# A change to a kernel

A Trainium2 kernel in raw Bass. Each change is traced through the code before it is run; then its result is given, and at the end why.

## The inputs

From the reference program:

~~~python
kernel_name = 'mk_flamingo_gated_d1_seqx_r4_3d3011'
~~~

The reference program's inputs, by name, type and shape:

~~~text
x: float32 [4, 512, 512]
ctx_1024: float32 [4, 512, 256]
g_xattn: float32 [1]
g_ffn: float32 [1]
L0_xattn_in_proj_w: float32 [512, 256]
L0_xattn_conv_w: float32 [512, 4]
L0_xattn_conv_b: float32 [512]
L0_xattn_x_proj_w: float32 [48, 512]
L0_xattn_dt_proj_w: float32 [512, 16]
L0_xattn_dt_proj_b: float32 [512]
L0_xattn_A_log: float32 [512, 16]
L0_xattn_D: float32 [512]
L0_ffn_Wr: float32 [32, 512]
L0_ffn_U: float32 [32, 512, 16]
L0_ffn_V: float32 [32, 16, 512]
L0_ffn_attr: float32 [32, 32]
L0_ffn_Wa: float32 [1, 32]
~~~

## The kernel

This version passes the check below. Parts that the changes do not touch are left out, as marked.

~~~python
from contextlib import ExitStack
import concourse.bass as bass
from concourse import mybir
ALU = mybir.AluOpType
ACT = mybir.ActivationFunctionType
F32 = mybir.dt.float32
I32 = mybir.dt.int32
U32 = mybir.dt.uint32
P = 128
Q = 4
EPS = 1e-5
GATE_EPS = 1e-8
RING = 12
DECAYS = 3
BANKS = 3
U_RING = 6
POOL_SETS = [[2, 5], [2, 4, 6], [2, 4, 6], [1, 3, 5, 7]]
def flamingo(nc, x, ctx_t, g_xattn, g_ffn, in_w_t, conv_w, conv_b, x_w_t, dt_w_t, dt_b, a_log, d_skip,
             router_t, u_w, v_w, attr_t, attr_w, out):
    B, L, E = x.shape
# ... lines 21 to 23 left out
    NS = a_log.shape[1]
# ... lines 25 to 29 left out
    PAIRS = NS // 2
    TILES = B * Q
    BLOCKS = B * Q
    H = L // 2
    PHASE = [(b, k, 0, L) for b in range(B - 1) for k in range(Q)]
    PHASE += [(B - 1, k, c0, H) for c0 in (0, H) for k in range(Q)]
    F = len(PHASE)
    LAST = F - 1
    SPLIT = Q * (B - 1)
    EARLY = TILES - 2
    assert L == E == Q * P and S * R == Q * P and TAPS == 4 and NS == 16
    def rows_ready(T):
        return Q * (T // Q + 1) if T < EARLY else F
    def pool_pairs(b):
        return POOL_SETS[b]
    def pe_pairs(b):
        return [p for p in range(PAIRS) if p not in POOL_SETS[b]]
    def by_act(b, p):
# ... lines 48 to 56 stand in the diff
    def position(tile):
        return NS * tile[0] + tile[1]
    def first_phase(b):
        return PHASE.index((b, 0, 0, L if b + 1 < B else H))
    STATS = {}
    for T in range(EARLY):
        STATS.setdefault(rows_ready(T) + (0, 0, 1, 2)[T % Q] if rows_ready(T) < F else rows_ready(T), []).append(T)
    TURN = {}
    def pass_through(kind, i):
        TURN[kind, i] = len(TURN)
    pass_through("b", 0)
    pass_through("du", 0)
    for f in range(F):
# ... lines 70 to 75 left out
        if f < LAST:
            pass_through("du", f + 1)
        if Q <= f < EARLY + Q:
# ... lines 79 to 82 left out
    with ExitStack() as ctx:
# ... lines 84 to 87 left out
        def sem(name):
            return ctx.enter_context(nc.semaphore(name))
# ... lines 90 to 96 left out
        a_neg = sb("a_neg", [P, Q, NS])
# ... lines 98 to 108 left out
        gx = sb("gx", [P, 1])
        gf = sb("gf", [P, 1])
# ... lines 111 to 118 left out
        dbu = sb("dbu", [P, 2, 2, L])
        skipped = sb("skipped", [P, L])
        c_bc = sb("c_bc", [P, NS, L])
        delta = sb("delta", [P, 2, L])
        du = sb("du", [P, L])
# ... lines 124 to 155 left out
        p_s = [psum(f"p_s{i}", [P, L]) for i in range(BANKS)]
# ... lines 157 to 164 left out
        s_second = sem("prepare_weights_loaded")
        s_w = sem("weights_loaded")
# ... lines 167 to 170 left out
        s_bbc = [sem(f"b_broadcast{i}") for i in range(PAIRS)]
        s_cbc = [sem(f"c_broadcast{i}") for i in range(PAIRS)]
# ... lines 173 to 175 left out
        ac_k = sem("act_constants")
# ... lines 177 to 180 left out
        pe_turn = sem("pe_turned")
# ... lines 182 to 199 left out
        ac_out = sem("act_out")
        ve_tap = sem("dve_taps")
# ... lines 202 to 207 stand in the diff
        ve_fs = sem("dve_residual_statistics")
        ve_top = sem("dve_top")
        ve_g = sem("dve_gates")
        ve_hug = sem("dve_gated_hu")
        po_diag = sem("pool_diagonals")
        po_dbu = sem("pool_dbu")
        po_du = sem("pool_du")
# ... lines 215 to 218 left out
        bank_open = [p_s[0], p_s[1], p_s[2], p_v, p_f]
# ... lines 220 to 225 left out
        def h_of(T):
            return h[:, :] if T < EARLY else close_place(T, 0)
        def ht_of(T):
            return h_t[:, :, :] if T < EARLY else close_place(T, 1).rearrange("p (k m) -> p k m", m=P)
        def hug_of(T):
            return hug[:, :] if T < EARLY else close_place(T, 2)
        def hugt_of(T):
            return hug_t[:, :, :] if T < EARLY else close_place(T, 3).rearrange("p (k m) -> p k m", m=P)
        def ot_of(T):
            return ot[:, :] if T < EARLY else state[:, T % Q, :]
        p_y_rows = p_y[:, :, :].rearrange("p t m -> p (t m)")
        v_close = {14: p_v, 15: p_f}
        hu_close = {14: p_pr, 15: p_s[0]}
        sc_close = {14: p_s[1], 15: p_y_rows}
        turn_close = {15: p_s[2]}
        def v_bank(T):
            return v_close.get(T, p_v)
        def hu_bank(T):
            return hu_close.get(T, p_f)
        def sc_bank(T):
            return sc_close.get(T, p_f)
# ... lines 247 to 254 left out
        def diagonals_of(p):
            return pair_b[:, p, :].rearrange("p (n t m) -> p n t m", n=2, m=P)
# ... lines 257 to 266 stand in the diff
            def load_ctx(b):
                eng.dma_start(cx[:, :, :], ctx_t[b].rearrange("(k p) l -> p k l", p=P)).then_inc(s_cx, 16)
            def load_x(b, k):
                eng.dma_start(xs[:, b % 2, k, :], x[b, k * P:(k + 1) * P, :]).then_inc(s_x[b % 2][k], 16)
            def store_bc(b):
                eng.wait_ge(ac_xd, b + 1)
                eng.dma_start(bc_rows[b * 2 * NS:(b + 1) * 2 * NS, :], xd[BROW:BROW + 2 * NS, :]).then_inc(s_cst, 16)
                eng.wait_ge(s_cst, 16 * (b + 1))
            def broadcast(b, row, dest):
                rows = bc_rows[b * 2 * NS + row:b * 2 * NS + row + 2, :].rearrange("a l -> (a l)")
                return eng.dma_start(dest.rearrange("p a l -> p (a l)"), rows.partition_broadcast(P))
            def broadcast_b(b, p):
                if b:
                    before = first_phase(b) - 1
                    if p in pool_pairs(b - 1):
                        eng.wait_ge(po_dbu, by_pool[before, p] + 1)
                    else:
                        eng.wait_ge(pe_dbu, by_pe[before, 2 * p + 1] + 1)
                broadcast(b, 2 * p, rows_of_b(p)).then_inc(s_bbc[p], 16)
            def broadcast_c(b, p):
                if b:
                    eng.wait_ge(po_cs, PAIRS * (Q * b - 1) + p + 1)
                broadcast(b, NS + 2 * p, c_bc[:, 2 * p:2 * p + 2, :]).then_inc(s_cbc[p], 16)
# ... lines 290 to 297 left out
            with nc.allow_non_contiguous_dma(reason="one number for each channel"):
                eng.dma_start(cb[:, :], conv_b.rearrange("(c p) -> p c", p=P)).then_inc(s_conv, 16)
                eng.dma_start(dsk[:, :], d_skip.rearrange("(c p) -> p c", p=P)).then_inc(s_second, 16)
            by_channel = x_w_t.rearrange("(c p) k -> p c k", p=P)
            eng.dma_start(w_small[:, :, 0:DR], by_channel[:, :, 0:DR]).then_inc(s_second, 16)
            eng.dma_start(w_small[:, :, BROW:], by_channel[:, :, DR:]).then_inc(s_second, 16)
            eng.dma_start(w_dt[0:DR, :], dt_w_t).then_inc(s_second, 16)
            eng.dma_start(w_dt[DR:DR + 1, :], dt_b.rearrange("(a e) -> a e", a=1)).then_inc(s_second, 16)
            eng.dma_start(a_neg[:, :, :], a_log.rearrange("(c p) n -> p c n", p=P)).then_inc(s_second, 16)
            eng.dma_start(at_sb, attr_t).then_inc(s_w, 16)
            eng.dma_start(router[:, :, :], router_t.rearrange("(c p) s -> p c s", p=P)).then_inc(s_w, 16)
            with nc.allow_non_contiguous_dma(reason="one number for each partition"):
# ... lines 310 to 331 stand in the diff
                turning = k == Q - 1 and b + 1 < B
                if k == 3 and b + 2 < B:
                    eng.wait_ge(pe_in, Q * (b + 2))
                    load_ctx(b + 2)
                if turning:
                    store_bc(b + 1)
                    broadcast_c(b + 1, 0)
                    broadcast_b(b + 1, pool_pairs(b + 1)[0])
                    broadcast_c(b + 1, 1)
                    broadcast_b(b + 1, pool_pairs(b + 1)[1])
                if f >= 6:
                    store_out(f - 6)
                if turning:
                    broadcast_c(b + 1, 2)
                    broadcast_c(b + 1, 3)
                    for p in pool_pairs(b + 1)[2:]:
                        broadcast_b(b + 1, p)
                if k == 0 and b and b + 1 < B:
                    eng.wait_ge(ve_x2, 2 * Q * b)
                    for j in range(Q):
                        load_x(b + 1, j)
                if turning:
                    for p in range(4, PAIRS):
                        broadcast_c(b + 1, p)
            for T in range(EARLY, TILES):
# ... lines 357 to 359 left out
        def _(eng):
# ... lines 361 to 371 left out
                              pattern=[[0, 1]], channel_multiplier=1).then_inc(po_k, 1)
            def diagonals(b, i):
# ... lines 374 to 380 stand in the diff
                    if p in pool_pairs(b - 1):
                        eng.wait_ge(po_dbu, by_pool[before, p] + 1)
                    else:
                        eng.wait_ge(pe_dbu, by_pe[before, 2 * p + 1] + 1)
                rows = b_t[:, 2 * p:2 * p + 2, :].rearrange("p n t -> p (n t)")
                eng.affine_select(out=diagonals_of(p).rearrange("p n t m -> p (n t) m"),
                                  in_=rows.unsqueeze(2).to_broadcast([P, 2 * Q, P]),
                                  compare_op=ALU.is_equal, fill=0.0, base=0, pattern=[[0, 2 * Q], [-1, P]],
                                  channel_multiplier=1).then_inc(po_diag, 1)
# ... lines 390 to 398 stand in the diff
                b, k, c0, w = PHASE[f]
                i = by_pool[f, p]
                if k == 0 and c0 == 0:
                    eng.wait_ge(s_bbc[p], 16 * broadcasts_of_b(b, p))
# ... lines 403 to 410 stand in the diff
                b, k, c0, w = PHASE[f]
                g = NS * f + 2 * p
                eng.wait_ge(ve_scan, g + 2)
# ... lines 414 to 416 left out
                if c0 + w < L:
                    eng.tensor_copy(carry[:, k, 2 * p:2 * p + 2], pair[:, :, w - 1]).then_inc(po_carry, 1)
                    eng.wait_ge(po_carry, PAIRS * (f - SPLIT) + p + 1)
                eng.tensor_tensor(pair, pair, c_bc[:, 2 * p:2 * p + 2, c0:c0 + w], ALU.mult).then_inc(po_cs, 1)
            def scale_of_z(b):
                eng.wait_ge(ve_zs, 2 * Q * (b + 1))
                if b >= 2:
                    eng.wait_ge(ac_z, 2 * Q * (b - 1))
                eng.tensor_tensor(zv[:, 0, :], zmv[:, :, 1], eps_c[:, :], ALU.add).then_inc(po_zs, 1)
                eng.wait_ge(po_zs, ZOPS * b + 1)
                eng.tensor_tensor(zv[:, 1, :], zv[:, 0, :], minus_half[:, :], ALU.pow).then_inc(po_zs, 1)
                eng.wait_ge(po_zs, ZOPS * b + 2)
                eng.tensor_tensor(zr[:, b % 2, 0, :], zv[:, 1, :], half[:, :], ALU.mult).then_inc(po_zs, 1)
                eng.tensor_tensor(zv[:, 0, :], zv[:, 1, :], minus_half[:, :], ALU.mult).then_inc(po_zs, 1)
                eng.wait_ge(po_zs, ZOPS * b + 4)
                eng.tensor_tensor(zr[:, b % 2, 1, :], zmv[:, :, 0], zv[:, 0, :], ALU.mult).then_inc(po_zs, 1)
                eng.wait_ge(po_zs, ZOPS * b + 5)
                eng.wait_ge(ac_k, 2)
                eng.tensor_scalar(zr[:, b % 2, 2:4, :], zr[:, b % 2, 0:2, :], gx[:, :], None, ALU.mult).then_inc(po_zs, 1)
            def scale_of_f(T):
                i = T % Q
                eng.wait_ge(ve_fs, FOPS * T + 3)
                if T >= Q:
                    eng.wait_ge(ac_h, T - Q + 1)
# ... lines 441 to 451 stand in the diff
                pairs = pool_pairs(b)
                turning = k == Q - 1 and b + 1 < B
# ... lines 454 to 459 stand in the diff
                    times_b(f, pairs[1])
                if turned:
                    for i in range(3, len(pe_pairs(b)) - 1):
                        diagonals(b, i)
                for T in STATS.get(f - 1, [])[1:]:
                    scale_of_f(T)
# ... lines 466 to 468 left out
                if turned:
                    diagonals(b, len(pe_pairs(b)) - 1)
# ... lines 471 to 474 left out
                if early_u and not many:
                    times_u(f + 1)
# ... lines 477 to 479 left out
                if f < LAST and not (early_u and not many):
                    times_u(f + 1)
                times_c(f, 4)
                if f < LAST and PHASE[f + 1][0] == b and not many:
# ... lines 484 to 499 stand in the diff
                times_c(f, 7)
            for T in range(EARLY, TILES):
                scale_of_f(T)
        @block.tensor
        def _(eng):
            def in_projection(q):
                b, e = q // Q, q % Q
                eng.wait_ge(s_cx, 16 * (b + 1))
                if q == 1:
                    eng.wait_ge(s_rest, 16)
                if q >= 5:
                    eng.wait_ge(ve_dl, q - 3)
                for k in range(KD):
                    mm = eng.matmul(conv_bank(q)[:, :], w_in[:, k, e * P:(e + 1) * P], cx[:, k, :],
# ... lines 514 to 521 stand in the diff
                    mm.then_inc(pe_xd, 1)
            def dt_projection(f):
                b, e, c0, w = PHASE[f]
# ... lines 525 to 530 stand in the diff
            def bank_free(kind, i):
                if kind in ("h", "hug") and i in turn_close:
                    if kind == "hug":
                        eng.wait_ge(ac_turn, TURN["h", i] + 1)
                    else:
                        eng.wait_ge(ve_scan, NS * F)
                elif kind == "hug" and i == EARLY:
                    eng.wait_ge(ac_turn, TURN["h", i] + 1)
                elif TURN[kind, i]:
                    eng.wait_ge(ac_turn, TURN[kind, i])
            def turn_b(b):
                eng.wait_ge(ac_xd, b + 1)
                bank_free("b", b)
                for t in range(Q):
                    mm = eng.transpose(p_tr[:, t, 0:NS], xd[BROW:BROW + NS, t * P:(t + 1) * P],
                                       ident[BROW:BROW + NS, BROW:BROW + NS])
                mm.then_inc(pe_turn, 1)
            def turn(kind, i, source, blocks=Q):
                bank_free(kind, i)
                for k in range(blocks):
# ... lines 551 to 557 stand in the diff
                turn("sz", f, zh[:, :], PHASE[f][3] // P)
            def turn_h(T):
                eng.wait_ge(ac_h, T + 1)
                turn("h", T, h_of(T))
            def turn_gated(T):
                eng.wait_ge(ve_hug, T + 1)
                turn("hug", T, hug_of(T))
# ... lines 565 to 573 stand in the diff
                    eng.wait_ge(po_diag, DIAGONALS.index((b, n // 2)) + 1)
                if g >= BANKS:
                    eng.wait_ge(ve_scan, g - BANKS + 1)
                for t in range(w // P):
                    mm = eng.matmul(p_s[g % BANKS][:, t * P:(t + 1) * P], du_t[:, f % 2, t, :], diagonals_of(n // 2)[:, n % 2, c0 // P + t, :],
                                    start=(t == 0), stop=(t == w // P - 1))
                mm.then_inc(pe_dbu, 1)
            def skip(f):
# ... lines 582 to 584 left out
                else:
                    eng.wait_ge(ac_k, 4)
# ... lines 587 to 590 left out
            def add_y(f, n):
                eng.wait_ge(po_cs, PAIRS * f + n // 2 + 1)
                blocks = PHASE[f][3] // P
                for t in range(blocks):
                    mm = eng.matmul(p_y[:, t, :], slot(NS * f + n)[:, t * P:(t + 1) * P], ident[:, :], is_transpose=True,
                                    start=False, stop=(n == NS - 1 and t == blocks - 1))
                mm.then_inc(pe_y, 1)
            def scores(T):
                eng.wait_ge(ac_turn, TURN["h", T] + 1)
                if T and T < EARLY:
                    eng.wait_ge(ve_hug, T)
                if T == EARLY:
                    eng.wait_ge(ve_scan, NS * F)
                if T > EARLY:
                    eng.wait_ge(ve_x2, 2 * F)
# ... lines 606 to 608 left out
            def times_u_weights(T, blocks):
                if 0 in blocks:
                    if T < EARLY:
                        eng.wait_ge(ve_g, GOPS * (T + 1))
                    else:
                        eng.wait_ge(ve_hug, EARLY)
# ... lines 615 to 618 left out
            def times_v(T, blocks):
                if 0 in blocks:
                    eng.wait_ge(ac_pre, T + 1)
                    eng.wait_ge(ac_turn, TURN["hug", T] + 1)
                for k in blocks:
                    mm = eng.matmul(v_bank(T)[:, :], hugt_of(T)[:, k, :], v_sb[:, k, :], start=False, stop=(k == Q - 1),
                                    skip_group_check=True)
# ... lines 626 to 638 stand in the diff
                turning = k == Q - 1 and b + 1 < B
                tail = f - 6
                mid = f - 5 if f - 5 < EARLY else -1
# ... lines 642 to 648 stand in the diff
                    if n == 11:
                        skip(f)
                    for m in HELD.get(n, []):
                        add_y(f, m)
                    if n == 1:
                        if f == 0:
                            eng.wait_ge(s_w, 16 * 5)
                            eng.wait_ge(ve_k, 3)
# ... lines 657 to 662 stand in the diff
                        if f:
                            turn_sz(f - 1)
                        if mid >= 0:
                            scores(mid)
# ... lines 667 to 679 left out
                    if n == 8 and mid >= 0:
                        times_u_weights(mid, [0, 1])
                    if n == 9 and f + 5 < BLOCKS:
                        in_projection(f + 5)
                    if n == 10 and mid >= 0:
                        times_u_weights(mid, [2])
                    if n == 12 and mid >= 0:
# ... lines 687 to 693 stand in the diff
            for n in range(9, NS):
                add_y(LAST, n)
            turn_h(14)
            scores(14)
            turn_h(15)
# ... lines 699 to 706 left out
        def _(eng):
            def conv_first(q):
                eng.wait_ge(pe_in, q + 1)
                if q >= 5:
                    eng.wait_ge(ve_dl, q - 3)
                eng.activation(conv_v(q), conv_bank(q)[:, :], ACT.Identity, bias=cb[:, q % Q:q % Q + 1],
                               scale=cw[:, q % Q, TAPS - 1:TAPS]).then_inc(ac_cv, 1)
            def tanh_v(q):
                eng.wait_ge(ve_tap, 3 * q + 3)
                eng.activation(conv_bank(q)[:, :], conv_v(q), ACT.Tanh).then_inc(ac_th, 1)
            def copy_small(b):
                eng.wait_ge(pe_xd, b + 1)
                if b:
                    eng.wait_ge(pe_dt, Q * b)
                    eng.wait_ge(s_cst, 16 * b)
                    eng.wait_ge(pe_turn, TURN["b", b - 1] + 1)
                eng.activation(xd[:, :], p_pr[0:BROW + 2 * NS, :], ACT.Identity, bias=one_row[:, :]).then_inc(ac_xd, 1)
            def softplus(f, part):
                w = PHASE[f][3]
                sp = vsp[:, 0:w]
                if part == 0:
# ... lines 728 to 733 stand in the diff
                    eng.wait_ge(ac_sp, 3 * f + 1)
                    eng.activation(sp, sp, ACT.Exp, scale=-1.0).then_inc(ac_sp, 1)
# ... lines 736 to 738 left out
            def copy_turn(kind, i, dest):
                eng.wait_ge(pe_turn, TURN[kind, i] + 1)
                blocks = PHASE[i][3] // P if kind in ("du", "sz") else Q
                bank = turn_bank(kind, i)
                eng.activation(dest, bank[:, :, 0:NS] if kind == "b" else bank[:, 0:blocks, :], ACT.Copy).then_inc(ac_turn, 1)
            def copy_b(b):
                if b:
                    if b > 1:
                        eng.wait_ge(ac_diag, 2 * Q * (b - 1))
                    eng.wait_ge(po_diag, DIAGONALS.index((b, pe_pairs(b)[0])))
                copy_turn("b", b, b_t[:, :, :].rearrange("p n t -> p t n"))
            def copy_du(f):
                if f >= 2:
                    eng.wait_ge(pe_dbu, by_pe[f - 2, PE_LAST[f - 2]] + 1)
                copy_turn("du", f, du_t[:, f % 2, 0:PHASE[f][3] // P, :])
            def diagonals(b, part):
                p = pe_pairs(b)[-1]
                n = 2 * p + part // 2
                if part == 0:
                    before = first_phase(b) - 1
                    eng.wait_ge(ac_turn, TURN["b", b] + 1)
                    if p in pool_pairs(b - 1):
                        eng.wait_ge(po_dbu, by_pool[before, p] + 1)
                    else:
                        eng.wait_ge(pe_dbu, by_pe[before, 2 * p + 1] + 1)
                for t in range(part % 2 * 2, part % 2 * 2 + 2):
                    eng.activation(diagonals_of(p)[:, n % 2, t, :], ident[:, :], ACT.Copy,
                                   scale=b_t[:, n, t:t + 1]).then_inc(ac_diag, 1)
            def decay(f, n):
                b, k, c0, w = PHASE[f]
# ... lines 769 to 775 stand in the diff
                else:
                    i = by_pe[f, n]
                    if i >= DECAYS:
                        eng.wait_ge(ve_scan, position(PE_TILES[i - DECAYS]) + 1)
                    to = da[:, i % DECAYS, 0:w]
                eng.activation(to, delta[:, f % 2, 0:w], ACT.Exp, scale=a_neg[:, k, n:n + 1]).then_inc(ac_da, 1)
# ... lines 782 to 787 left out
            def z_part(f, part):
                b, k, c0, w = PHASE[f]
                source = xs[:, b % 2, k, c0:c0 + w]
                if part == 0:
                    eng.wait_ge(po_zs, ZOPS * (b + 1))
                    eng.wait_ge(s_x[b % 2][k], 16 * (b // 2 + 1))
                    if f:
                        eng.wait_ge(pe_turn, TURN["sz", f - 1] + 1)
                    eng.activation(zh[:, 0:w], source, ACT.Identity, bias=zr[:, b % 2, 3, k:k + 1],
                                   scale=zr[:, b % 2, 2, k:k + 1]).then_inc(ac_z, 1)
                else:
                    if f >= 6:
                        eng.wait_ge(ac_out, f - 5)
                    eng.activation(p_v[:, 0:w], source, ACT.Tanh, bias=zr[:, b % 2, 1, k:k + 1],
# ... lines 802 to 806 left out
            def normed(T):
                eng.wait_ge(po_fs, 2 * T + 2)
                if T and T < EARLY:
                    eng.wait_ge(pe_turn, TURN["h", T - 1] + 1)
                if T == EARLY:
                    eng.wait_ge(po_cs, PAIRS * F)
                eng.activation(h_of(T), x2_of(T), ACT.Identity, bias=fr[:, T % Q, 1:2],
                               scale=fr[:, T % Q, 0:1]).then_inc(ac_h, 1)
            def place_residual(T):
                if T < EARLY:
                    eng.wait_ge(ve_sz, T + 6)
                else:
                    eng.wait_ge(ve_x2, 2 * F)
                eng.activation(v_bank(T)[:, :], x2_of(T), ACT.Copy).then_inc(ac_pre, 1)
            def copy_h(T):
                if T and T < EARLY:
                    eng.wait_ge(pe_hu, T)
                copy_turn("h", T, ht_of(T))
            def exp_scores(T):
# ... lines 826 to 828 left out
                eng.activation(sc_bank(T)[:, S:2 * S], sc_bank(T)[:, 0:S], ACT.Exp, bias=nmx[:, T % Q:T % Q + 1],
                               accum_out=z_sum[:, T % Q:T % Q + 1]).then_inc(ac_e, 1)
            def copy_gated(T):
                if T and T < EARLY:
                    eng.wait_ge(pe_v, T)
                copy_turn("hug", T, hugt_of(T))
            def copy_out(T):
                eng.wait_ge(pe_v, T + 1)
                if T and T < EARLY:
                    eng.wait_ge(s_out, 16 * T)
                if T == EARLY:
                    eng.wait_ge(pe_y, NS * F)
                eng.activation(ot_of(T), v_bank(T)[:, :], ACT.Copy).then_inc(ac_out, 1)
            eng.wait_ge(po_k, 6)
            eng.activation(table[:, :], minus_half[:, 0:1], ACT.Exp)
            eng.wait_ge(ve_k, 2)
            conv_first(0)
            for q in range(1, Q):
# ... lines 847 to 862 stand in the diff
                turning = k == Q - 1 and b + 1 < B
                tail = f - 6
                mid = f - 5 if f - 5 < EARLY else -1
                for n in range(NS):
                    decay(f, n)
# ... lines 868 to 881 stand in the diff
                            copy_sz(f - 1)
                        if tail >= 0:
# ... lines 884 to 889 left out
                    if n == 6 and mid >= 0:
                        exp_scores(mid)
# ... lines 892 to 901 left out
                    if n == 12 and f + 5 < BLOCKS:
                        conv_first(f + 5)
# ... lines 904 to 907 left out
                    if n == 15:
                        if f < LAST:
# ... lines 910 to 916 stand in the diff
            normed(14)
            copy_h(14)
            normed(15)
# ... lines 920 to 928 left out
        def _(eng):
            def tap(q, s):
                if s == 1:
                    eng.wait_ge(ac_cv, q + 1)
                else:
                    eng.wait_ge(ve_tap, 3 * q + s - 1)
                eng.scalar_tensor_tensor(out=conv_v(q)[:, s:], in0=conv_bank(q)[:, 0:L - s],
                                         scalar=cw[:, q % Q, TAPS - 1 - s:TAPS - s], in1=conv_v(q)[:, s:],
                                         op0=ALU.mult, op1=ALU.add).then_inc(ve_tap, 1)
            def silu_u(q):
# ... lines 939 to 941 left out
                eng.scalar_tensor_tensor(out=u[:, q % U_RING, :], in0=conv_bank(q)[:, :], scalar=1.0, in1=conv_v(q),
                                         op0=ALU.add, op1=ALU.mult).then_inc(ve_u, 1)
            def combine(f):
                w = PHASE[f][3]
# ... lines 946 to 952 stand in the diff
                b, k = q // Q, q % Q
                eng.wait_ge(s_x[b % 2][k], 16 * (b // 2 + 1))
                if q:
                    eng.wait_ge(ve_zs, 2 * q)
                eng.bn_stats(zst[:, :], xs[:, b % 2, k, :]).then_inc(ve_zs, 1)
                eng.wait_ge(ve_zs, 2 * q + 1)
                if b:
                    eng.wait_ge(po_zs, ZOPS * b)
                eng.bn_aggr(zmv[:, k, :], zst[:, :]).then_inc(ve_zs, 1)
# ... lines 962 to 968 stand in the diff
                else:
                    i = by_pe[f, n]
                    eng.wait_ge(pe_dbu, i + 1)
                    decayed, added = da[:, i % DECAYS, 0:w], p_s[g % BANKS][:, 0:w]
# ... lines 973 to 975 left out
                first = 0.0
                if c0:
# ... lines 978 to 983 stand in the diff
                eng.scalar_tensor_tensor(out=zh[:, 0:w], in0=p_v[:, 0:w], scalar=1.0, in1=zh[:, 0:w], op0=ALU.add,
                                         op1=ALU.mult).then_inc(ve_sz, 1)
            def gate_y(f, part):
                b, k, c0, w = PHASE[f]
                cols, rows, blocks = slice(k * P, (k + 1) * P), slice(c0 // P, (c0 + w) // P), slice(0, w // P)
                if part == 0:
                    eng.wait_ge(pe_y, NS * (f + 1))
                    eng.wait_ge(ac_turn, TURN["sz", f] + 1)
                    eng.tensor_tensor(p_y[:, blocks, :], p_y[:, blocks, :], sz_t[:, blocks, :], ALU.mult).then_inc(ve_x2, 1)
# ... lines 993 to 1001 left out
            def f_statistics(T, part):
# ... lines 1003 to 1006 left out
                elif part == 1:
# ... lines 1008 to 1014 left out
            def best_two(T, part):
# ... lines 1016 to 1020 left out
                elif part == 1:
# ... lines 1022 to 1024 left out
                    eng.tensor_scalar(nmx[:, i:i + 1], top[:, i, 0:1], -1.0, None, ALU.mult).then_inc(ve_top, 1)
# ... lines 1026 to 1030 left out
            def gates(T, part):
# ... lines 1032 to 1035 left out
                if part == 0:
                    eng.wait_ge(ac_e, T + 1)
                    eng.wait_ge(ve_top, 4 * T + 4)
                    eng.scalar_tensor_tensor(out=e1, in0=iota_f[:, :], scalar=top_f[:, i, 0:1], in1=ex,
                                             op0=ALU.is_equal, op1=ALU.mult).then_inc(ve_g, 1)
                    eng.scalar_tensor_tensor(out=e2[:, i, :], in0=iota_f[:, :], scalar=top_f[:, i, 1:2], in1=ex,
                                             op0=ALU.is_equal, op1=ALU.mult).then_inc(ve_g, 1)
                elif part == 1:
                    made(2)
                    eng.scalar_tensor_tensor(out=em, in0=e1, scalar=1.0, in1=e2[:, i, :], op0=ALU.mult,
                                             op1=ALU.add, accum_out=a[:, 0:1]).then_inc(ve_g, 1)
                elif part == 2:
                    made(3)
                    eng.tensor_scalar(a[:, 1:2], z_sum[:, i:i + 1], GATE_EPS, a[:, 0:1], ALU.mult, ALU.add).then_inc(ve_g, 1)
                    eng.scalar_tensor_tensor(out=gsc[:, i, :], in0=em, scalar=1.0, in1=aw[:, :], op0=ALU.mult,
                                             op1=ALU.mult, accum_out=a[:, 3:4]).then_inc(ve_g, 1)
                    made(4)
                    eng.reciprocal(a[:, 2:3], a[:, 1:2]).then_inc(ve_g, 1)
                elif part == 3:
                    made(6)
                    eng.tensor_scalar(a[:, 4:5], a[:, 3:4], a[:, 2:3], 0.2, ALU.mult, ALU.mult).then_inc(ve_g, 1)
                elif part == 4:
                    made(7)
                    eng.tensor_scalar(a[:, 5:6], a[:, 4:5], 0.9, a[:, 2:3], ALU.add, ALU.mult).then_inc(ve_g, 1)
                else:
                    made(8)
                    eng.tensor_scalar(gw[:, i, :], em, a[:, 5:6], gf[:, :], ALU.mult, ALU.mult).then_inc(ve_g, 1)
            def gate_hu(T):
                eng.wait_ge(pe_hu, T + 1)
                eng.wait_ge(ve_g, GOPS * (T + 1))
                if T and T < EARLY:
                    eng.wait_ge(pe_turn, TURN["hug", T - 1] + 1)
                if T == 0:
                    eng.wait_ge(pe_k, 1)
                eng.tensor_tensor(hug_of(T).rearrange("p (s r) -> p s r", r=R),
                                  hu_bank(T)[:, :].rearrange("p (s r) -> p s r", r=R),
                                  gw[:, T % Q, :].unsqueeze(2).to_broadcast([P, S, R]), ALU.mult).then_inc(ve_hug, 1)
            eng.wait_ge(s_conv, 32)
            eng.tensor_scalar(cw[:, :, :], cw[:, :, :], 0.5, None, ALU.mult).then_inc(ve_k, 1)
            eng.tensor_scalar(cb[:, :], cb[:, :], 0.5, None, ALU.mult).then_inc(ve_k, 1)
            eng.wait_ge(ve_k, 2)
            def taps(q):
                for s in range(1, TAPS):
                    tap(q, s)
            taps(0)
            for q in range(1, Q):
                taps(q)
                silu_u(q - 1)
# ... lines 1084 to 1102 stand in the diff
                        eng.tensor_scalar(aw[:, :], aw[:, :], 1.0, None, ALU.add).then_inc(ve_k, 1)
                        eng.wait_ge(ve_k, 5)
                        eng.reciprocal(aw[:, :], aw[:, :]).then_inc(ve_k, 1)
                        eng.wait_ge(ve_k, 6)
                    if n == (1 if f % Q else 14) and f + Q < BLOCKS:
                        z_statistics(f + Q)
                    if n == 2 and mid >= 0:
                        best_two(mid, 0)
                        best_two(mid, 1)
                    if n == 3 and mid >= 0:
                        best_two(mid, 2)
                    if n == 4 and mid >= 0:
                        gates(mid, 0)
                    if n == 5 and mid >= 0:
                        gates(mid, 1)
                        gates(mid, 2)
                    if n == 6 and mid >= 0:
                        gates(mid, 3)
                        gates(mid, 4)
                        gates(mid, 5)
# ... lines 1123 to 1128 left out
                    stats = STATS.get(f, [])
                    if n == 10:
                        if stats:
                            f_statistics(stats[0], 0)
                        if f + 5 < BLOCKS:
                            tap(f + 5, 1)
# ... lines 1135 to 1206 left out
~~~

## The check

Each version is built for the chip and then run in the instruction-level simulator with its race detector on. The run must end, and the outputs must be finite and agree with the reference within bounds. A version can fail by a data race, a semaphore race, a deadlock, NaN or inf, wrong values, a read of memory that it has not written, or a refusal by the build. The simulator fills memory that was never written with NaN and refuses most reads of bytes that still belong to an earlier tile.

## Change 1, to the kernel above

~~~diff
--- before.py
+++ after.py
@@ -48,9 +48,12 @@
         return b > 0 and p == pe_pairs(b)[-1]
     def on_pool(f, n):
         return n // 2 in POOL_SETS[PHASE[f][0]]
-    PE_TILES = [(f, n) for f in range(F) for n in range(NS) if not on_pool(f, n)]
+    def on_dve(f, n):
+        return f == 0 and n < 2
+    PE_TILES = [(f, n) for f in range(F) for n in range(NS) if not on_pool(f, n) and not on_dve(f, n)]
     POOL_TILES = [(f, p) for f in range(F) for p in pool_pairs(PHASE[f][0])]
-    DIAGONALS = [(b, p) for b in range(B) for p in pe_pairs(b) if not by_act(b, p)]
+    DIAGONALS = [(0, p) for p in pe_pairs(0)[1:] + [0]]
+    DIAGONALS += [(b, p) for b in range(1, B) for p in pe_pairs(b) if not by_act(b, p)]
     by_pe = {tile: i for i, tile in enumerate(PE_TILES)}
     by_pool = {tile: i for i, tile in enumerate(POOL_TILES)}
     PE_LAST = dict(PE_TILES)
@@ -202,6 +205,8 @@
         ve_u = sem("dve_u")
         ve_dl = sem("dve_delta")
         ve_zs = sem("dve_z_statistics")
+        ve_du = sem("dve_du")
+        ve_dbu = sem("dve_dbu")
         ve_scan = sem("dve_scanned")
         ve_sz = sem("dve_silu_z")
         ve_x2 = sem("dve_gated_y_and_residual")
@@ -257,10 +262,15 @@
         def rows_of_b(p):
             return pair_b[:, p, :].rearrange("p (n l) -> p n l", n=2)
         def broadcasts_of_b(b, p):
-            return sum(p in pool_pairs(a) for a in range(b + 1))
+            return sum(p in pool_pairs(a) for a in range(b + 1)) + (p == 0)
         ZOPS = 6
         FOPS = 3
         GOPS = 9
+        def wait_for_du(eng, f):
+            if f:
+                eng.wait_ge(po_du, f)
+            else:
+                eng.wait_ge(ve_du, 1)
         block = ctx.enter_context(nc.Block())
         @block.sync
         def _(eng):
@@ -310,22 +320,22 @@
                 eng.dma_start(wa_sb[:, :], attr_w.rearrange("a k -> k a")).then_inc(s_w, 16)
                 eng.dma_start(gx[:, :], g_xattn.partition_broadcast(P)).then_inc(s_w, 16)
                 eng.dma_start(gf[:, :], g_ffn.partition_broadcast(P)).then_inc(s_w, 16)
+            for k in range(Q):
+                load_x(0, k)
             eng.wait_ge(pe_in, Q)
             load_ctx(1)
-            store_bc(0)
-            broadcast_b(0, 2)
-            broadcast_c(0, 0)
-            broadcast_c(0, 1)
-            broadcast_b(0, 5)
-            for p in range(2, 5):
-                broadcast_c(0, p)
-            for k in range(Q):
-                load_x(0, k)
-            for p in range(5, PAIRS):
-                broadcast_c(0, p)
             for k in range(Q):
                 load_x(1, k)
             eng.dma_start(u_sb[:, :, :], u_w.rearrange("(c p) n -> p c n", p=P)).then_inc(s_uv, 16)
+            store_bc(0)
+            broadcast_b(0, 0)
+            broadcast_c(0, 0)
+            broadcast_b(0, 2)
+            broadcast_c(0, 1)
+            broadcast_c(0, 2)
+            broadcast_b(0, 5)
+            for p in range(3, PAIRS):
+                broadcast_c(0, p)
             eng.dma_start(v_sb[:, :, :], v_w.rearrange("(c p) n -> p c n", p=P)).then_inc(s_uv, 16)
             for f in range(F):
                 b, k, c0, w = PHASE[f]
@@ -374,7 +384,9 @@
                 p = pe_pairs(b)[i]
                 if by_act(b, p):
                     return
-                if i == 0:
+                if (b, p) == (0, 0):
+                    eng.wait_ge(ve_dbu, 2)
+                if i == 0 or b == 0:
                     eng.wait_ge(ac_turn, TURN["b", b] + 1)
                 if b:
                     before = first_phase(b) - 1
@@ -390,9 +402,10 @@
             def times_u(f):
                 b, k, c0, w = PHASE[f]
                 eng.wait_ge(ve_dl, f + 1)
-                if f:
-                    eng.wait_ge(pe_turn, TURN["du", f - 1] + 1)
-                    eng.wait_ge(po_dbu, by_pool[f, pool_pairs(b)[0]])
+                eng.wait_ge(pe_turn, TURN["du", f - 1] + 1)
+                eng.wait_ge(po_dbu, by_pool[f, pool_pairs(b)[0]])
+                if f == 1:
+                    eng.wait_ge(ve_dbu, 2)
                 eng.tensor_tensor(du[:, 0:w], delta[:, f % 2, 0:w], u[:, (Q * b + k) % U_RING, c0:c0 + w],
                                   ALU.mult).then_inc(po_du, 1)
             def times_b(f, p):
@@ -403,8 +416,10 @@
                 if i >= 2:
                     before, q = POOL_TILES[i - 2]
                     eng.wait_ge(ve_scan, NS * before + 2 * q + 2)
+                elif i == 1:
+                    eng.wait_ge(ve_scan, 2)
                 if p == pool_pairs(b)[0]:
-                    eng.wait_ge(po_du, f + 1)
+                    wait_for_du(eng, f)
                 eng.tensor_tensor(dbu[:, i % 2, :, 0:w], du[:, 0:w].unsqueeze(1).to_broadcast([P, 2, w]),
                                   rows_of_b(p)[:, :, c0:c0 + w], ALU.mult).then_inc(po_dbu, 1)
             def times_c(f, p):
@@ -441,11 +456,11 @@
                 eng.tensor_tensor(fr[:, i, 0:1], fmv[:, i, 1:2], minus_half[:, 0:1], ALU.pow).then_inc(po_fs, 1)
                 eng.wait_ge(po_fs, 2 * T + 1)
                 eng.tensor_scalar(fr[:, i, 1:2], fmv[:, i, 0:1], fr[:, i, 0:1], -1.0, ALU.mult, ALU.mult).then_inc(po_fs, 1)
-            diagonals(0, 0)
+            scale_of_z(0)
             diagonals(0, 1)
-            times_u(0)
+            diagonals(0, 2)
             times_b(0, pool_pairs(0)[0])
-            for i in range(2, len(pe_pairs(0))):
+            for i in range(3, len(pe_pairs(0))):
                 diagonals(0, i)
             for f in range(F):
                 b, k, c0, w = PHASE[f]
@@ -454,6 +469,8 @@
                 turned = k == 0 and b and c0 == 0
                 many = len(pairs) == Q
                 times_c(f, 0)
+                if f == 0:
+                    diagonals(0, 0)
                 if many:
                     times_b(f, pairs[1])
                 elif len(pairs) == 3:
@@ -484,16 +501,16 @@
                     times_b(f + 1, pairs[0])
                 if turning:
                     diagonals(b + 1, 0)
+                if k == 0 and STATS.get(f):
+                    scale_of_f(STATS[f][0])
                 times_c(f, 5)
                 if f < LAST and (PHASE[f + 1][0] != b or many):
                     times_b(f + 1, pool_pairs(PHASE[f + 1][0])[0])
-                if STATS.get(f):
+                if k and STATS.get(f):
                     scale_of_f(STATS[f][0])
                 if turning:
                     scale_of_z(b + 1)
                     diagonals(b + 1, 1)
-                if f == 0:
-                    scale_of_z(0)
                 times_c(f, 6)
                 if turning:
                     diagonals(b + 1, 2)
@@ -514,8 +531,8 @@
                                     start=(k == 0), stop=(k == KD - 1))
                 mm.then_inc(pe_in, 1)
             def small_projection(b, blocks):
-                eng.wait_ge(ve_u, Q * b + Q)
                 for k in blocks:
+                    eng.wait_ge(ve_u, Q * b + Q if b else k + 1)
                     mm = eng.matmul(p_pr[0:BROW + 2 * NS, :], w_small[:, k, :], u[:, (Q * b + k) % U_RING, :],
                                     start=(k == 0), stop=(k == Q - 1))
                 if Q - 1 in blocks:
@@ -525,6 +542,7 @@
                 eng.wait_ge(ac_xd, b + 1)
                 if f:
                     eng.wait_ge(ve_dl, f)
+                if f > 1:
                     eng.wait_ge(ve_u, min(f + Q, BLOCKS))
                 eng.matmul(p_pr[:, 0:w], w_dt[:, e * P:(e + 1) * P], xd[0:DR + 1, c0:c0 + w],
                            start=True, stop=True).then_inc(pe_dt, 1)
@@ -551,7 +569,7 @@
                     mm = eng.transpose(turn_bank(kind, i)[:, k, :], source[:, k * P:(k + 1) * P], ident[:, :])
                 mm.then_inc(pe_turn, 1)
             def turn_du(f):
-                eng.wait_ge(po_du, f + 1)
+                wait_for_du(eng, f)
                 turn("du", f, du[:, :], PHASE[f][3] // P)
             def turn_sz(f):
                 eng.wait_ge(ve_sz, f + 1)
@@ -565,9 +583,11 @@
             def make_dbu(f, n):
                 b, k, c0, w = PHASE[f]
                 g = NS * f + n
-                if n == 0:
+                if n == 0 or g == 2:
                     eng.wait_ge(ac_turn, TURN["du", f] + 1)
-                if by_act(b, n // 2):
+                if b == 0 and n == 0:
+                    eng.wait_ge(po_diag, DIAGONALS.index((0, 0)) + 1)
+                elif by_act(b, n // 2):
                     if k == 0 and c0 == 0:
                         eng.wait_ge(ac_diag, 2 * Q * (b - 1) + Q * (n % 2 + 1))
                 elif k == 0 and c0 == 0 and n % 2 == 0:
@@ -626,13 +646,14 @@
                 if Q - 1 in blocks:
                     mm.then_inc(pe_v, 1)
             eng.wait_ge(s_first, 16)
-            for q in range(5):
+            for q in range(Q):
                 in_projection(q)
             eng.wait_ge(s_second, 16 * 6)
             eng.wait_ge(po_k, 9)
             small_projection(0, range(Q))
             dt_projection(0)
             turn_b(0)
+            in_projection(4)
             turn_du(0)
             for f in range(F):
                 b, k, c0, w = PHASE[f]
@@ -642,7 +663,7 @@
                 if f == 5:
                     eng.wait_ge(s_uv, 32)
                 for n in range(NS):
-                    if not on_pool(f, n):
+                    if (f, n) in by_pe:
                         make_dbu(f, n)
                     if f and n < 8:
                         add_y(f - 1, n + 8)
@@ -657,6 +678,8 @@
                             eng.matmul(p_y_rows[:, 0:S], wa_wide, at_sb, start=True, stop=True).then_inc(pe_k, 1)
                         if turning:
                             small_projection(b + 1, range(0, 2))
+                    if n == 1 and mid >= 0 and mid % Q == 0:
+                        turn_h(mid)
                     if n == 2:
                         if turning:
                             small_projection(b + 1, range(2, Q))
@@ -687,7 +710,7 @@
                         times_u_weights(mid, [3])
                     if n == 13 and f < LAST:
                         turn_du(f + 1)
-                    if n == 15 and Q <= f < EARLY + Q:
+                    if n == 15 and Q <= f < EARLY + Q and f % Q:
                         turn_h(f - Q)
             add_y(LAST, 8)
             turn_sz(LAST)
@@ -728,6 +751,7 @@
                     eng.wait_ge(pe_dt, f + 1)
                     if f:
                         eng.wait_ge(ve_dl, f)
+                    if f > 1:
                         eng.wait_ge(ve_u, min(f + Q, BLOCKS))
                     eng.activation(sp, p_pr[:, 0:w], ACT.Abs).then_inc(ac_sp, 1)
                 elif part == 1:
@@ -769,7 +793,7 @@
                 g = NS * f + n
                 if n == 0:
                     eng.wait_ge(ve_dl, f + 1)
-                if on_pool(f, n):
+                if (f, n) not in by_pe:
                     if g >= BANKS:
                         eng.wait_ge(ve_scan, g - BANKS + 1)
                     to = p_s[g % BANKS][:, 0:w]
@@ -847,16 +871,17 @@
                 conv_first(q)
                 tanh_v(q - 1)
             tanh_v(Q - 1)
-            conv_first(4)
+            eng.wait_ge(s_second, 16 * 6)
+            eng.activation(a_neg[:, :, :], a_neg[:, :, :], ACT.Exp).then_inc(ac_k, 1)
+            eng.wait_ge(s_w, 16 * 5)
+            eng.activation(gx[:, :], gx[:, :], ACT.Tanh).then_inc(ac_k, 1)
+            eng.activation(gf[:, :], gf[:, :], ACT.Tanh).then_inc(ac_k, 1)
             eng.wait_ge(po_k, 9)
             copy_small(0)
             softplus(0, 0)
             softplus(0, 1)
             copy_b(0)
-            eng.wait_ge(s_second, 16 * 6)
-            eng.activation(a_neg[:, :, :], a_neg[:, :, :], ACT.Exp).then_inc(ac_k, 1)
             softplus(0, 2)
-            copy_du(0)
             eng.wait_ge(ve_k, 4)
             for f in range(F):
                 b, k, c0, w = PHASE[f]
@@ -868,14 +893,16 @@
                     if b and k == 0 and c0 == 0 and n in (2, 4, 6, 8):
                         diagonals(b, n // 2 - 1)
                     if f == 0 and n == 1:
+                        copy_du(0)
+                        conv_first(4)
+                    if f == 0 and n == 5:
                         tanh_v(4)
-                    if f == 0 and n == 3:
-                        eng.wait_ge(s_w, 16 * 5)
-                        eng.activation(gx[:, :], gx[:, :], ACT.Tanh).then_inc(ac_k, 1)
-                        eng.activation(gf[:, :], gf[:, :], ACT.Tanh).then_inc(ac_k, 1)
+                    if f == 0 and n == 4:
                         eng.wait_ge(pe_k, 1)
                         eng.activation(aw[:, :], p_y_rows[:, 0:S], ACT.Exp, scale=-1.0).then_inc(ac_k, 1)
-                    if n == 1 and mid >= 0:
+                    if n == 0 and mid >= 0 and mid % Q == 0:
+                        normed(mid)
+                    if n == (1 if mid % Q else 2) and mid >= 0:
                         copy_h(mid)
                     if n == 3:
                         if f:
@@ -910,7 +937,7 @@
                             copy_du(f + 1)
                         if f + 5 < BLOCKS:
                             tanh_v(f + 5)
-                        if Q <= f < EARLY + Q:
+                        if Q <= f < EARLY + Q and f % Q:
                             normed(f - Q)
             copy_sz(LAST)
             place_residual(14)
@@ -946,7 +973,7 @@
                 eng.wait_ge(ac_sp, 3 * f + 3)
                 if f >= 2:
                     eng.wait_ge(ac_da, NS * (f - 1))
-                    eng.wait_ge(po_du, f - 1)
+                    wait_for_du(eng, f - 2)
                 eng.scalar_tensor_tensor(out=delta[:, f % 2, 0:w], in0=p_pr[:, 0:w], scalar=0.0, in1=vsp[:, 0:w],
                                          op0=ALU.max, op1=ALU.add).then_inc(ve_dl, 1)
             def z_statistics(q):
@@ -962,7 +989,10 @@
             def scan(f, n):
                 b, k, c0, w = PHASE[f]
                 g = NS * f + n
-                if on_pool(f, n):
+                if on_dve(f, n):
+                    eng.wait_ge(ve_dbu, n + 1)
+                    decayed, added = p_s[g % BANKS][:, :], dbu[:, 1, n, :]
+                elif on_pool(f, n):
                     i = by_pool[f, n // 2]
                     eng.wait_ge(po_dbu, i + 1)
                     decayed, added = p_s[g % BANKS][:, 0:w], dbu[:, i % 2, n % 2, 0:w]
@@ -978,6 +1008,10 @@
                     eng.wait_ge(po_carry, PAIRS * (f - Q - SPLIT) + n // 2 + 1)
                     first = carry[:, k, n:n + 1]
                 eng.tensor_tensor_scan(slot(g)[:, 0:w], decayed, added, first, ALU.mult, ALU.add).then_inc(ve_scan, 1)
+            def first_dbu(n):
+                if n == 0:
+                    eng.wait_ge(s_bbc[0], 16)
+                eng.tensor_tensor(dbu[:, 1, n, :], du[:, :], rows_of_b(0)[:, n, :], ALU.mult).then_inc(ve_dbu, 1)
             def silu_z(f):
                 w = PHASE[f][3]
                 eng.wait_ge(ac_z, 2 * f + 2)
@@ -1084,19 +1118,25 @@
             silu_u(Q - 1)
             eng.wait_ge(s_w, 16 * 5)
             eng.tensor_copy(wa_wide, wa_sb[:, :].to_broadcast([AD, P])).then_inc(ve_k, 1)
-            taps(4)
             eng.wait_ge(po_k, 9)
             eng.tensor_copy(iota_f[:, :], iota_i[:, :])
             eng.wait_ge(ac_k, 1)
             eng.tensor_scalar(a_neg[:, :, :], a_neg[:, :, :], -1.0, None, ALU.mult).then_inc(ve_k, 1)
+            for q in range(Q):
+                z_statistics(q)
             combine(0)
+            eng.wait_ge(ve_dl, 1)
+            eng.tensor_tensor(du[:, :], delta[:, 0, :], u[:, 0, :], ALU.mult).then_inc(ve_du, 1)
+            eng.wait_ge(ve_du, 1)
+            first_dbu(0)
+            first_dbu(1)
             for f in range(F):
                 mid = f - 5 if f - 5 < EARLY else -1
                 for n in range(NS):
                     scan(f, n)
-                    if f == 0 and 8 <= n < 8 + Q:
-                        z_statistics(n - 8)
-                    if f == 0 and n == 4:
+                    if f == 0 and 2 <= n < 5:
+                        tap(4, n - 1)
+                    if f == 0 and n == 6:
                         silu_u(4)
                     if f == 0 and n == 7:
                         eng.wait_ge(ac_k, 4)
~~~

### Trace

1. Hunks in order.
- Tables: `on_dve` takes tiles (0,0) and (0,1) out of `PE_TILES`; `DIAGONALS` for batch 0 becomes pairs 1,3,4,6,7,0.
- New semaphores `ve_du`, `ve_dbu`; `broadcasts_of_b` gains `(p == 0)`; `wait_for_du` is new.
- Sync: `load_x(0)` first, `load_x(1)` and `u_sb` before `store_bc(0)`, new `broadcast_b(0, 0)`.
- Pool: `diagonals(0,0)` waits for `ve_dbu`; `times_u` starts at f=1; `times_b` i=1 waits for `ve_scan` 2; `scale_of_z(0)` moves first; `scale_of_f` for k=0 moves before `times_c(f, 5)`.
- PE: per-block `ve_u` waits, no `ve_u` wait in `dt_projection(1)`, later `in_projection(4)`, `turn_h` for T%4==0 moves to the next phase's n=1.
- ACT: constants earlier; `conv_first(4)`, `copy_du(0)`, `tanh_v(4)` later; `normed` and `copy_h` for T%4==0 move.
- DVE: z statistics earlier, first `du` and two products here, taps of block 4 later.

2. Constants. B=4 and Q=4 give F=12+8=20 and EARLY=14. Pool pairs of batch 0 are 2 and 5; PE pairs are 0,1,3,4,6,7. Does the diagonal order match? Pool calls i=1,2, then 3,4,5, then i=0 after `times_c(0,0)`: pairs 1,3,4,6,7,0, the same as the list. `make_dbu(0,2)` waits for `po_diag` 1. `make_dbu(1,0)` takes `DIAGONALS.index((0, 0)) + 1` = 6. For b=1, `copy_b` waits for index 6, so all six batch-0 reads of `b_t` are done.

3. Bytes of `pair_b` pair 0. DMA writes them (`s_bbc[0]` 16), `first_dbu(0)` waits for that, and the pool overwrites them after `eng.wait_ge(ve_dbu, 2)`. Pair 0 is in no POOL_SET, so the extra `(p == 0)` is never used in a wait. Batch 1 does not broadcast it either.

4. `du` and `dbu`. DVE writes `du`, increments `ve_du`, waits for it, and then reads. That self-wait matters, because the Trainium skill's VectorE page says DRAIN does not make a same-engine read-after-write safe. `combine(0)` is followed by `wait_ge(ve_dl, 1)` for the same reason. Pool's first `times_b` uses `dbu[:,0]` after `ve_du` 1. Its i=1 tile writes `dbu[:,1]`; could it overwrite DVE's products? `elif i == 1: eng.wait_ge(ve_scan, 2)` comes after both scans of them. `times_u(1)` overwrites `du` after `pe_turn` 2 (du 0 turned), `po_dbu` 2 and `ve_dbu` 2, so all three readers are covered.

5. Counts of `po_du`. `times_u(1)` makes it 1, so phase f is value f, as `wait_for_du` says. `combine(3)` waits for 1, the read of `delta[:,1]` by `times_u(1)`. `combine(2)` waits for `ve_du` 1. The waits of `silu_u` are left out; were one of them on `po_du`, the count is one lower now, and phase 2's product is already issued by the time block 7 needs it.

6. PSUM of the first tiles. `decay(0,0)` and `decay(0,1)` now write `p_s[0]` and `p_s[1]`, which were convolution banks. `decay` at n=0 waits for `ve_dl` 1, and `combine(0)` comes after `silu_u(0..3)` on VectorE, a strict FIFO queue. `p_s[2]` goes to PE at g=2, where `if n == 0 or g == 2` restores the `ac_turn` wait. `make_dbu(0,3)` reuses `p_s[0]` after `ve_scan` 1; `decay(0,4)` reuses `p_s[1]` after `ve_scan` 2. The scan takes one PSUM input and one SBUF input, which is legal on VectorE.

7. Do the startup waits form a ring? Pool's `scale_of_z(0)` needs `ve_zs` 8 and `ac_k` 2. `ve_zs` needs `load_x(0)`, issued with no wait, and `ac_k` 1. ACT gives `ac_k` 1 to 3 after `s_second` 96 and `s_w` 80, all issued before sync's first `pe_in` wait. PE goes small projection, dt, `turn_b`, then `in_projection(4)`, which needs `load_ctx(1)` after `pe_in` 4. Then `turn_du(0)` waits for `ve_du`, which needs ACT's softplus only. ACT's `copy_du(0)` sits after `decay(0,1)`, which waits for nothing from PE's loop. No ring.

8. Block 4. `conv_first(4)` is at ACT n=1; DVE's taps follow scans 2, 3, 4; `tanh_v(4)` after `decay(0,5)` needs `ve_tap` 15. Scan 4 needs `decay(0,4)` and `po_dbu` 1, both earlier. `decay(0,5)` needs `ve_scan` 3. `silu_u(4)` at n=6 needs the tanh, already issued. `pe_k` comes from PE n=1, before ACT n=4. This closes.

9. Dropping `ve_u` 5 from `dt_projection(1)` and `softplus(1,0)`: can block 4 share `p_pr` or `vsp`? `conv_bank` and `conv_v` are left out. In the passing order `in_projection(4)` preceded `small_projection(0)` into `p_pr`, and `conv_first(4)` preceded `softplus(0,0)` into `vsp` while the block's data was still live. Sharing would have destroyed it, so both are separate. `bank_open` lists `p_f` fifth. `conv_v(4)` now lives to scan 6 rather than scan 4; its place is not printed, and neither is that of `conv_v(0..3)` against the earlier loads of `xs[:,1]` and `u_sb`. This remains a risk.

10. `small_projection(0)` reads `u[:,k]` after `ve_u` k+1, exactly its producer. The z statistics of block 4 still wait for `po_zs` 6 before overwriting `zmv`.

11. Moved h turns. T=0,4,8,12 went from n=15 of f=4,8,12,16 to n=1 of f=5,9,13,17; T=1 to 3 and so on stay, through T=13 at f=17. Does the TURN order hold? After `du` f+1 comes h in the printed tail of the `pass_through` loop, and in the new code h is turned before the phase's `turn_sz`, which is printed in the n==2 block. `turn_b` belongs to f%4==3. ACT copies `du` at n=15, h at n=2, sz at n=3: same order.

12. Ring through those moves? At f=5, ACT `normed(0)` after `decay(5,0)` needs `po_fs` 2, from pool in f=4. PE `turn_h(0)` at n=1 needs it. ACT `copy_h(0)` follows `decay(5,2)`, which needs no scan of n=2. DVE's `best_two` after scan 2 can thus likely be served: among what `scores` needs is `make_dbu` up to early n, each waiting for a scan three tiles back.

13. Earlier `scale_of_f(T)` at k=0 (f=4,8,12,16) needs `ve_fs` 3T+3, from DVE at n=10 and on. Could those scans need `times_c(f,5)`? Scan n=15 reuses a slot 12 tiles back, n=3, pair 1. The phase's last `times_b` must precede `times_b(f + 1, pairs[0])`; nothing stands between `times_c(f, 4)` and the moved call except that next-phase one, and for `many` none after `times_c(f, 5)`, so it is issued earlier. No cycle shows.

14. Weighing. No printed line gives a fault. The riskiest new access is DVE's products in `dbu[:,1]` against pool's i=1 tile, closed by `eng.wait_ge(ve_scan, 2)`. Left open is the unprinted place of the convolution temporaries; were it to bite, a data race would be the form. The forecast is a pass.

Verdict before the run: it passes the check (chance of passing: 77 in 100).

### Result

The version passed the check. It also gave the right result on a Trainium2 chip.

## Why change 1 passed

A near version deadlocked:

~~~text
DeadlockException: Deadlock detected!
simulate(): machine quiescent with 9 timeline(s) still parked — deadlock:
  Core 0: DVE waits for PE, PE waits for DVE.
  Core 0: DVE is stuck at I-5830 (EventSemaphore, just before kernel.py:1008): pe_dbu (Sem141) is 2 and must be >= 3. PE I-1123 (Matmult, kernel.py:597) would add 1, but comes 5 instructions after I-1117, where PE is stuck; 187 more instructions would add to it.
  Core 0: PE is stuck at I-1117 (Matmult, kernel.py:546): dve_u (Sem161) is 4 and must be >= 5. DVE I-5833 (TensorScalarPtr, kernel.py:967) would add 1, but comes 2 instructions after I-5830, where DVE is stuck; 11 more instructions would add to it.
[cut]
~~~

From that version to this one:

~~~diff
--- before.py
+++ after.py
@@ -533,5 +533,5 @@
             def small_projection(b, blocks):
                 for k in blocks:
-                    eng.wait_ge(ve_u, Q * b + k + 1)
+                    eng.wait_ge(ve_u, Q * b + Q if b else k + 1)
                     mm = eng.matmul(p_pr[0:BROW + 2 * NS, :], w_small[:, k, :], u[:, (Q * b + k) % U_RING, :],
                                     start=(k == 0), stop=(k == Q - 1))
@@ -543,4 +543,5 @@
                 if f:
                     eng.wait_ge(ve_dl, f)
+                if f > 1:
                     eng.wait_ge(ve_u, min(f + Q, BLOCKS))
                 eng.matmul(p_pr[:, 0:w], w_dt[:, e * P:(e + 1) * P], xd[0:DR + 1, c0:c0 + w],
@@ -751,4 +752,5 @@
                     if f:
                         eng.wait_ge(ve_dl, f)
+                    if f > 1:
                         eng.wait_ge(ve_u, min(f + Q, BLOCKS))
                     eng.activation(sp, p_pr[:, 0:w], ACT.Abs).then_inc(ac_sp, 1)
~~~

The easiest place to break was block 4's late finish. `silu_u(4)`, the fifth `ve_u` increment, now runs on DVE after `scan(0, 6)`. Formerly it ran at n=4, and a pool tile fed that scan.

In the near version `dt_projection(1)` waited for `min(f + Q, BLOCKS)` = 5. The message shows PE stuck there with `ve_u` at 4. DVE is stuck wanting `pe_dbu` 3. Batch 0's PE tiles start (0,2), (0,3), (0,6), so 3 is `make_dbu(0, 6)`, which PE issues after the blocked projection. DVE's increment of `ve_u` stands behind that scan: a ring, decided by code order and named by the message.

`if f > 1:` removes the wait for phase 1 only. `wait_ge(ve_dl, f)` remains, so `combine(0)` has read `p_pr` and `vsp`. The `q >= 5` waits on `ve_dl` in `in_projection` and `conv_first` suggest that only blocks from 5 on use those places (likely; `conv_bank` and `conv_v` are left out). Phase 2 still waits for `ve_u` 6, block 5.

`softplus(1, 0)` carried the same wait on ACT; its call is left out, and keeping that wait alone was not run. The message shows no part for the `small_projection` hunk.

The trace in hindsight. Step 9 decided that dropping `ve_u` 5 is safe, by the old issue order; steps 7 and 8 found no ring but never placed `dt_projection(1)` against `make_dbu(0, 6)`.

Step 7, "needs ACT's softplus only": false. `ve_du` also stands behind DVE's waits for `s_w` 80, `po_k` 9, `ac_k` 1 and `s_x`; these are met.

Step 13, "for `many` none after `times_c(f, 5)`": false. The `or many` line issues the next phase's `times_b` there, after the moved call at f=12 and 16.

Step 11's "printed tail" rests on left-out lines, as do step 5's `silu_u` remark and step 9's places. The pass, in simulator and on chip, shows no fault from these or from the longer life of block 4's data.

To carry over. When a producer is moved later on its queue, list every wait for its count on other engines, and check that none stands ahead of work the producer's queue needs first. Before dropping a wait for one trip, check that another wait or an explicit drain covers the buffer that trip reuses.
